# A change to a kernel

A Trainium2 kernel in Tile. Each change is traced through the code before it is run; then its result is given, and at the end why.

## The kernel

This version passes the check below.

~~~python
from contextlib import ExitStack
import concourse.bass as bass
import concourse.tile as tile
from concourse import mybir
from concourse.masks import make_identity
from concourse._compat import with_exitstack
F32 = mybir.dt.float32
AF = mybir.ActivationFunctionType
ALU = mybir.AluOpType
P = 128
LN_EPS = 1e-5
RMS_EPS = 1e-6
@with_exitstack
def tile_gnn_stack(ctx: ExitStack, tc: tile.TileContext, a: dict, out: bass.AP):
    nc = tc.nc
    B, N, D = a["x"].shape
    NC = N // P
    DC = D // P
    HID0 = a["L0_gnn_W1"].shape[1]
    HID3 = a["L3_gnn_W1"].shape[1]
    FC0 = HID0 // P
    FC3 = HID3 // P
    HC = NC // 2
    const = ctx.enter_context(tc.tile_pool(name="const", bufs=1))
    load = ctx.enter_context(tc.tile_pool(name="load", bufs=3))
    work = ctx.enter_context(tc.tile_pool(name="work", bufs=2))
    small = ctx.enter_context(tc.tile_pool(name="small", bufs=4))
    psum = ctx.enter_context(tc.tile_pool(name="psum", bufs=8, space=bass.MemoryType.PSUM))
    def diagonal(adjT):
        flat = adjT.rearrange("p m n -> p (m n)")
        step = N + P
        return [flat[:, m * step : m * step + P] for m in range(NC)]
    def row(name):
        v = a[name]
        t = const.tile([P, v.shape[0]], F32, tag=name, name=name)
        nc.gpsimd.dma_start(t, v.partition_broadcast(P))
        return t
    def col(name):
        v = a[name]
        t = const.tile([P, v.shape[0] // P], F32, tag=name + "_c", name=name + "_c")
        with nc.allow_non_contiguous_dma(reason="a small vector, once"):
            nc.gpsimd.dma_start(t, v.rearrange("(c p) -> p c", p=P))
        return t
    def weight(name):
        w = a[name]
        t = const.tile([P, w.shape[0] // P, w.shape[1]], F32, tag=name, name=name)
        nc.scalar.dma_start(t, w.rearrange("(c p) f -> p c f", p=P))
        return t
    ident = const.tile([P, P], F32, tag="ident", name="ident")
    make_identity(nc, ident)
    ones = const.tile([P, 1], F32, tag="ones", name="ones")
    nc.vector.memset(ones, 1.0)
    mhalf = const.tile([P, 2 * NC], F32, tag="mhalf", name="mhalf")
    nc.vector.memset(mhalf, -0.5)
    eps0 = row("L0_gnn_eps")
    alpha = row("L1_gnn_alpha")
    eps3 = row("L3_gnn_epsilon")
    nalpha = const.tile([P, 1], F32, tag="nalpha", name="nalpha")
    nc.vector.tensor_scalar(nalpha, alpha, -1.0, None, op0=ALU.mult)
    one_eps0 = const.tile([P, 1], F32, tag="one_eps0", name="one_eps0")
    nc.vector.tensor_scalar(one_eps0, eps0, 1.0, None, op0=ALU.add)
    loop0 = const.tile([P, P], F32, tag="loop0", name="loop0")
    nc.vector.tensor_scalar(loop0, ident, one_eps0, None, op0=ALU.mult)
    loop3 = const.tile([P, P], F32, tag="loop3", name="loop3")
    nc.vector.tensor_scalar(loop3, ident, eps3, None, op0=ALU.mult)
    W1_0 = weight("L0_gnn_W1")
    W2_0 = weight("L0_gnn_W2")
    W_1 = weight("L1_gnn_W")
    Wrel = weight("L2_gnn_W_rel")
    Wroot = weight("L2_gnn_W_root")
    W1_3 = weight("L3_gnn_W1")
    W2_3 = weight("L3_gnn_W2")
    b1_0 = col("L0_gnn_b1")
    b2_0 = row("L0_gnn_b2")
    b_1 = row("L1_gnn_b")
    b_2 = row("L2_gnn_b_rel")
    g_2 = col("L2_gnn_ln_gamma")
    be_2 = col("L2_gnn_ln_beta")
    b1_3 = col("L3_gnn_b1")
    w_3 = col("L3_gnn_rms_weight")
    b2_3 = row("L3_gnn_b2")
    columns = [0]
    def bank():
        return psum.tile([P, N], F32, tag="ps", name="ps")
    def bank_tok():
        return psum.tile([P, HC, D], F32, tag="ps", name="pst")
    def mm(o, lhsT, rhs, start, stop):
        nc.tensor.matmul(o, lhsT, rhs, start=start, stop=stop)
        columns[0] += 4 * max(o.shape[-1], P // 2)
    def fold_norm(W, name):
        ps = bank()
        for k in range(DC):
            mm(
                ps[:, 0:D], be_2[:, k : k + 1].to_broadcast([P, P]), W[:, k, :],
                k == 0, k == DC - 1,
            )
        shift = const.tile([P, D], F32, tag=name, name=name)
        nc.vector.tensor_copy(shift, ps[:, 0:D])
        for k in range(DC):
            nc.vector.tensor_scalar(W[:, k, :], W[:, k, :], g_2[:, k : k + 1], None, op0=ALU.mult)
        return shift
    def tok(name, **kw):
        return work.tile([P, NC, D], F32, tag=name, name=name, **kw)
    def feat(name, n=DC, **kw):
        return work.tile([P, n, N], F32, tag=name, name=name, **kw)
    def half(t, h):
        return t[:, h * HC : (h + 1) * HC]
    def aggregate(aT, x, adjT, j):
        ps = bank()
        for m in range(NC):
            mm(ps, x[:, m, j * P : (j + 1) * P], adjT[:, m, :], m == 0, m == NC - 1)
        nc.scalar.activation(aT[:, j, :], ps, AF.Copy)
    def dense_tok(pairs, h):
        ps = bank_tok()
        steps = [(xT, W, k) for xT, W in pairs for k in range(W.shape[1])]
        for i in range(HC):
            c = h * HC + i
            for n, (xT, W, k) in enumerate(steps):
                mm(
                    ps[:, i, :], xT[:, k, c * P : (c + 1) * P], W[:, k, :],
                    n == 0, n == len(steps) - 1,
                )
        return ps
    def dense_feat(xT, W, f0):
        ps = [bank(), bank()]
        for k in range(DC):
            for i in range(2):
                f = f0 + i
                mm(ps[i], W[:, k, f * P : (f + 1) * P], xT[:, k, :], k == 0, k == DC - 1)
        return ps
    def column_sums(t):
        ps = bank()
        for c in range(NC):
            mm(ps[:, c : c + 1], t[:, c * P : (c + 1) * P], ones, True, True)
        return ps[:, 0:NC]
    class Norm:
        def __init__(self, r):
            self.r = r
            self.st = small.tile([P, NC, 6], F32, tag="st", name="st")
            self.mv = small.tile([P, NC, 2], F32, tag="mv", name="mv")
        def half(self, h):
            for c in range(h * HC, (h + 1) * HC):
                nc.vector.bn_stats(self.st[:, c, :], self.r[:, c, :])
                nc.vector.bn_aggr(self.mv[:, c, :], self.st[:, c, :])
        def scales(self, *affine):
            ve = small.tile([P, len(affine) * NC], F32, tag="ve", name="ve")
            for i, (m, add) in enumerate(affine):
                nc.vector.tensor_scalar(
                    ve[:, i * NC : (i + 1) * NC], self.mv[:, :, 1], m, add,
                    op0=ALU.mult, op1=ALU.add,
                )
            return inv_sqrt(ve, "rstd")
        def scaled(self, s, name):
            y = tok(name)
            for c in range(NC):
                nc.vector.tensor_scalar(
                    y[:, c, :], self.r[:, c, :], self.mv[:, c, 0:1], s[:, c : c + 1],
                    op0=ALU.subtract, op1=ALU.mult,
                )
            return y
    def inv_sqrt(ve, name):
        n = ve.shape[1]
        t = small.tile([P, n], F32, tag=name, name=name)
        nc.gpsimd.tensor_tensor(t, ve, mhalf[:, 0:n], op=ALU.pow)
        return t
    def plus_row(x, r, name):
        y = tok(name)
        for h in range(2):
            nc.gpsimd.tensor_add(half(y, h), half(x, h), r.unsqueeze(1).to_broadcast([P, HC, D]))
        return y
    def load_graph(b):
        adjT = load.tile([P, NC, N], F32, tag="adjT", name="adjT")
        x = load.tile([P, NC, D], F32, tag="x", name="x")
        nc.sync.dma_start(x, a["x"][b].rearrange("(p c) d -> p c d", c=NC))
        nc.sync.dma_start(adjT, a["adj"][b])
        return x, adjT
    def prepare(b):
        x, adjT = load_graph(b)
        dg = work.tile([P, NC, P], F32, tag="dg", name="dg")
        loops = diagonal(adjT)
        for m in range(NC):
            nc.gpsimd.tensor_copy(dg[:, m, :], loops[m])
        rows = work.tile([P, N], F32, tag="rows", name="rows")
        nc.gpsimd.tensor_add(rows, adjT[:, 0, :], adjT[:, 1, :])
        for m in range(2, NC):
            nc.gpsimd.tensor_add(rows, rows, adjT[:, m, :])
        for m in range(NC):
            nc.gpsimd.tensor_add(loops[m], dg[:, m, :], loop0)
        return x, adjT, dg, rows, plus_row(x, b2_0, "xb")
    def graph(b, ready, successor):
        x, adjT, dg, rows, xb = ready
        loops = diagonal(adjT)
        aT = feat("aT")
        for j in range(DC):
            aggregate(aT, x, adjT, j)
            yield 0
        for m in range(NC):
            nc.gpsimd.tensor_copy(loops[m], dg[:, m, :])
        h1 = feat("h1", FC0)
        for f0 in range(0, FC0, 2):
            for i, ps in enumerate(dense_feat(aT, W1_0, f0)):
                f = f0 + i
                nc.scalar.activation(h1[:, f, :], ps, AF.Relu, bias=b1_0[:, f : f + 1])
            yield WAIT_COPY if f0 + 2 == FC0 else 0
        norm = Norm(tok("r"))
        for h in range(2):
            ps = dense_tok([(h1, W2_0)], h)
            nc.vector.tensor_add(half(norm.r, h), ps, half(xb, h))
            norm.half(h)
            if h == 0:
                yield 0
        x = norm.scaled(norm.scales((1.0, LN_EPS)), "x1")
        yield WAIT_NORM
        aT = feat("aT")
        aggregate(aT, x, adjT, 0)
        yield 0
        pq = column_sums(rows)
        rs = small.tile([P, NC], F32, tag="rs", name="rs")
        nc.vector.tensor_copy(rs, pq)
        u = tok("u")
        for c in range(NC):
            nc.vector.scalar_tensor_tensor(
                u[:, c, :], shift_rel, rs[:, c : c + 1], shift_2, op0=ALU.mult, op1=ALU.add
            )
        aggregate(aT, x, adjT, 1)
        yield WAIT_COPY
        v = tok("v", bufs=1)
        neg = tok("neg", bufs=1)
        s = tok("s")
        norm = Norm(tok("r"))
        for h in range(2):
            ps = dense_tok([(aT, W_1)], h)
            for i in range(HC):
                c = h * HC + i
                nc.vector.scalar_tensor_tensor(
                    v[:, c, :], b_1, rs[:, c : c + 1], ps[:, i, :], op0=ALU.mult, op1=ALU.add
                )
            nc.scalar.activation(half(neg, h), half(v, h), AF.Relu, scale=-1.0)
            nc.vector.scalar_tensor_tensor(
                half(s, h), half(neg, h), nalpha, half(x, h), op0=ALU.mult, op1=ALU.add
            )
            nc.vector.scalar_tensor_tensor(
                half(norm.r, h), half(v, h), 0.0, half(s, h), op0=ALU.max, op1=ALU.add
            )
            norm.half(h)
        q = norm.scales((1.0 + LN_EPS, LN_EPS * LN_EPS), (0.25, 0.25 * LN_EPS))
        h = norm.scaled(q[:, 0:NC], "x2")
        xx = norm.scaled(q[:, NC : 2 * NC], "xb")
        yield WAIT_NORM2
        aT = feat("aT")
        hT = feat("h1")
        aggregate(aT, h, adjT, 0)
        yield 0
        for j in range(DC):
            ps = bank()
            for c in range(NC):
                nc.tensor.transpose(
                    ps[:, c * P : (c + 1) * P], h[:, c, j * P : (j + 1) * P], ident
                )
                columns[0] += 2 * P
            nc.scalar.activation(hT[:, j, :], ps, AF.Copy)
        aggregate(aT, h, adjT, 1)
        for m in range(NC):
            nc.gpsimd.tensor_add(loops[m], dg[:, m, :], loop3)
        yield WAIT_COPY
        t = tok("s")
        norm = Norm(tok("r"))
        for h in range(2):
            ps = dense_tok([(hT, Wroot), (aT, Wrel)], h)
            nc.vector.tensor_add(half(t, h), ps, half(u, h))
            nc.vector.scalar_tensor_tensor(
                half(norm.r, h), half(t, h), 0.0, half(xx, h), op0=ALU.max, op1=ALU.add
            )
            norm.half(h)
            if h == 0:
                yield 0
        x = norm.scaled(norm.scales((1.0, LN_EPS)), "x1")
        xb = plus_row(x, b2_3, "xb")
        yield WAIT_NORM
        aT = feat("aT")
        for j in range(DC):
            aggregate(aT, x, adjT, j)
            yield 0
        successor()
        hT = feat("hT", FC3)
        acc = work.tile([P, N], F32, tag="acc", name="acc")
        for f0 in range(0, FC3, 2):
            for i, ps in enumerate(dense_feat(aT, W1_3, f0)):
                f = f0 + i
                bias = b1_3[:, f : f + 1]
                nc.vector.tensor_scalar(hT[:, f, :], ps, bias, None, op0=ALU.add)
                if f == 0:
                    nc.scalar.activation(acc, ps, AF.Square, bias=bias)
                else:
                    sq = work.tile([P, N], F32, tag="sq", name="sq", bufs=3)
                    nc.scalar.activation(sq, ps, AF.Square, bias=bias)
                    nc.gpsimd.tensor_add(acc, acc, sq)
            yield WAIT_SQUARES if f0 + 2 == FC3 else 0
        pq = column_sums(acc)
        ve = small.tile([P, NC], F32, tag="ve", name="ve")
        nc.vector.tensor_scalar(ve, pq, 1.0 / HID3, RMS_EPS, op0=ALU.mult, op1=ALU.add)
        rstd = inv_sqrt(ve, "rstd")
        yield WAIT_RMS
        pr = bank()
        for c in range(NC):
            nc.tensor.transpose(
                pr[:, c * P : (c + 1) * P], rstd[:, c : c + 1].to_broadcast([P, P]), ident
            )
            columns[0] += 2 * P
        for f in range(FC3):
            nc.vector.tensor_mul(hT[:, f, :], hT[:, f, :], pr)
            nc.scalar.activation(hT[:, f, :], hT[:, f, :], AF.Silu, scale=w_3[:, f : f + 1])
        yield WAIT_SILU
        norm = Norm(tok("r"))
        for h in range(2):
            ps = dense_tok([(hT, W2_3)], h)
            nc.vector.tensor_add(half(norm.r, h), ps, half(xb, h))
            norm.half(h)
            if h == 0:
                yield 0
        y = norm.scaled(norm.scales((1.0, LN_EPS)), "x2")
        nc.sync.dma_start(out[b].rearrange("(p c) d -> p c d", c=NC), y)
    WAIT_COPY, WAIT_NORM, WAIT_NORM2 = 2000, 11000, 17000
    WAIT_SQUARES, WAIT_RMS, WAIT_SILU = 6000, 5000, 8000
    STREAMS = 2
    prepared = {}
    def prepare_next(b):
        if b < B:
            prepared[b] = prepare(b)
    for b in range(STREAMS):
        prepare_next(b)
    shift_rel = fold_norm(Wrel, "shift_rel")
    shift_2 = fold_norm(Wroot, "shift_2")
    nc.vector.tensor_add(shift_2, shift_2, b_2)
    def stream(first):
        for b in range(first, B, STREAMS):
            for wait in graph(b, prepared.pop(b), lambda: prepare_next(b + STREAMS)):
                yield b, wait
            yield b + STREAMS, 0
    with tc.manual_schedule(engines={mybir.EngineType.PE}):
        columns[0] = 0
        live = [[i, 0, stream(i)] for i in range(STREAMS)]
        while live:
            columns[0] = max(columns[0], min(s[1] for s in live))
            s = min(s for s in live if s[1] <= columns[0])
            try:
                s[0], wait = next(s[2])
                s[1] = columns[0] + wait
            except StopIteration:
                live.remove(s)
_OUT = ((32, 512, 256), "float32")
def kernel(**inputs):
    import numpy as _np
    import concourse.bacc as _bacc
    import concourse.tile as _tile
    from concourse import mybir as _mybir
    from concourse.bass_utils import run_bass_kernel_spmd as _run
    nc = _bacc.Bacc("TRN2", target_bir_lowering=False, num_devices=1)
    arrays, args = {}, {}
    for name, v in inputs.items():
        v = _np.asarray(v)
        if name == "adj":
            b, n, m = v.shape
            v = v.reshape(b, 128, n // 128, 128, m // 128).transpose(0, 3, 4, 2, 1)
            v = v.reshape(b, 128, m // 128, n)
        elif name == "L1_gnn_W":
            v = v.T
        v = _np.ascontiguousarray(v)
        if v.ndim == 0:
            v = v.reshape(1)
        arrays[f"in_{name}_dram"] = v
        args[name] = nc.dram_tensor(
            f"in_{name}_dram", v.shape, _mybir.dt.from_np(v.dtype), kind="ExternalInput"
        ).ap()
    out = nc.dram_tensor(
        "out_0_dram", _OUT[0], _mybir.dt.from_np(_np.dtype(_OUT[1])), kind="ExternalOutput"
    ).ap()
    with _tile.TileContext(nc) as tc:
        tile_gnn_stack(tc, args, out)
    r = _run(nc, [arrays], core_ids=[0])
    return r.results[0]["out_0_dram"]
~~~

## The check

Each version is built for the chip and then run in the instruction-level simulator with its race detector on. The run must end, and the outputs must be finite and agree with the reference within bounds. A version can fail by a data race, a semaphore race, a deadlock, NaN or inf, wrong values, a read of memory that it has not written, or a refusal by the build. The simulator fills memory that was never written with NaN and refuses most reads of bytes that still belong to an earlier tile. Tile gives a tile its slot at its first write; tiles of one tag take their slots in the order in which the code first writes them, while other ready work may be reordered; a deadlock over slots is found when the kernel is built. The race detector takes semaphore waits and drains, with what follows from them, as order. Queue order serves between TensorE's matmuls and transposes, except in the row-tile case below; on another engine it does not order a compute instruction's write after an earlier compute instruction's read, whatever the distance. It also counts as data races, when nothing orders them, two engines on one PSUM bank and 32-partition quadrant, reads included; two matmuls from different row tiles of one tiling mode into one bank and quadrant; and two Pool instructions in which different Q7 cores both read or both write the same 16 partitions, the cores being counted from each operand's start partition. A wait on an engine's compute instruction covers its earlier compute instructions. Most reads of SBUF or PSUM bytes last written under another tensor's name are refused, padding included.

## Change 1, to the kernel above

~~~diff
--- before.py
+++ after.py
@@ -21,8 +21,10 @@
     FC0 = HID0 // P
     FC3 = HID3 // P
     HC = NC // 2
+    STREAMS = 3
+    BUFS = {"xb": STREAMS, "s": 1, "v": 1, "neg": 1}
     const = ctx.enter_context(tc.tile_pool(name="const", bufs=1))
-    load = ctx.enter_context(tc.tile_pool(name="load", bufs=3))
+    load = ctx.enter_context(tc.tile_pool(name="load", bufs=2))
     work = ctx.enter_context(tc.tile_pool(name="work", bufs=2))
     small = ctx.enter_context(tc.tile_pool(name="small", bufs=4))
     psum = ctx.enter_context(tc.tile_pool(name="psum", bufs=8, space=bass.MemoryType.PSUM))
@@ -100,6 +102,7 @@
             nc.vector.tensor_scalar(W[:, k, :], W[:, k, :], g_2[:, k : k + 1], None, op0=ALU.mult)
         return shift
     def tok(name, **kw):
+        kw = {"bufs": BUFS.get(name, 2), **kw}
         return work.tile([P, NC, D], F32, tag=name, name=name, **kw)
     def feat(name, n=DC, **kw):
         return work.tile([P, n, N], F32, tag=name, name=name, **kw)
@@ -169,26 +172,22 @@
             nc.gpsimd.tensor_add(half(y, h), half(x, h), r.unsqueeze(1).to_broadcast([P, HC, D]))
         return y
     def load_graph(b):
-        adjT = load.tile([P, NC, N], F32, tag="adjT", name="adjT")
+        adjT = load.tile([P, NC, N], F32, tag="adjT", name="adjT", bufs=STREAMS + 1)
         x = load.tile([P, NC, D], F32, tag="x", name="x")
         nc.sync.dma_start(x, a["x"][b].rearrange("(p c) d -> p c d", c=NC))
         nc.sync.dma_start(adjT, a["adj"][b])
         return x, adjT
     def prepare(b):
         x, adjT = load_graph(b)
-        dg = work.tile([P, NC, P], F32, tag="dg", name="dg")
+        dg = work.tile([P, NC, P], F32, tag="dg", name="dg", bufs=STREAMS)
         loops = diagonal(adjT)
         for m in range(NC):
             nc.gpsimd.tensor_copy(dg[:, m, :], loops[m])
-        rows = work.tile([P, N], F32, tag="rows", name="rows")
-        nc.gpsimd.tensor_add(rows, adjT[:, 0, :], adjT[:, 1, :])
-        for m in range(2, NC):
-            nc.gpsimd.tensor_add(rows, rows, adjT[:, m, :])
         for m in range(NC):
             nc.gpsimd.tensor_add(loops[m], dg[:, m, :], loop0)
-        return x, adjT, dg, rows, plus_row(x, b2_0, "xb")
+        return x, adjT, dg, plus_row(x, b2_0, "xb")
     def graph(b, ready, successor):
-        x, adjT, dg, rows, xb = ready
+        x, adjT, dg, xb = ready
         loops = diagonal(adjT)
         aT = feat("aT")
         for j in range(DC):
@@ -196,6 +195,10 @@
             yield 0
         for m in range(NC):
             nc.gpsimd.tensor_copy(loops[m], dg[:, m, :])
+        rows = work.tile([P, N], F32, tag="rows", name="rows", bufs=1)
+        nc.gpsimd.tensor_add(rows, adjT[:, 0, :], adjT[:, 1, :])
+        for m in range(2, NC):
+            nc.gpsimd.tensor_add(rows, rows, adjT[:, m, :])
         h1 = feat("h1", FC0)
         for f0 in range(0, FC0, 2):
             for i, ps in enumerate(dense_feat(aT, W1_0, f0)):
@@ -217,15 +220,10 @@
         pq = column_sums(rows)
         rs = small.tile([P, NC], F32, tag="rs", name="rs")
         nc.vector.tensor_copy(rs, pq)
-        u = tok("u")
-        for c in range(NC):
-            nc.vector.scalar_tensor_tensor(
-                u[:, c, :], shift_rel, rs[:, c : c + 1], shift_2, op0=ALU.mult, op1=ALU.add
-            )
         aggregate(aT, x, adjT, 1)
         yield WAIT_COPY
-        v = tok("v", bufs=1)
-        neg = tok("neg", bufs=1)
+        v = tok("v")
+        neg = tok("neg")
         s = tok("s")
         norm = Norm(tok("r"))
         for h in range(2):
@@ -249,6 +247,11 @@
         yield WAIT_NORM2
         aT = feat("aT")
         hT = feat("h1")
+        u = tok("u")
+        for c in range(NC):
+            nc.vector.scalar_tensor_tensor(
+                u[:, c, :], shift_rel, rs[:, c : c + 1], shift_2, op0=ALU.mult, op1=ALU.add
+            )
         aggregate(aT, h, adjT, 0)
         yield 0
         for j in range(DC):
@@ -292,7 +295,7 @@
                 if f == 0:
                     nc.scalar.activation(acc, ps, AF.Square, bias=bias)
                 else:
-                    sq = work.tile([P, N], F32, tag="sq", name="sq", bufs=3)
+                    sq = work.tile([P, N], F32, tag="sq", name="sq", bufs=2)
                     nc.scalar.activation(sq, ps, AF.Square, bias=bias)
                     nc.gpsimd.tensor_add(acc, acc, sq)
             yield WAIT_SQUARES if f0 + 2 == FC3 else 0
@@ -322,7 +325,6 @@
         nc.sync.dma_start(out[b].rearrange("(p c) d -> p c d", c=NC), y)
     WAIT_COPY, WAIT_NORM, WAIT_NORM2 = 2000, 11000, 17000
     WAIT_SQUARES, WAIT_RMS, WAIT_SILU = 6000, 5000, 8000
-    STREAMS = 2
     prepared = {}
     def prepare_next(b):
         if b < B:
~~~

### Trace

1. The diff, in order.
   - `STREAMS` moves to the top and goes from 2 to 3. `BUFS` gives `xb` 3 slots and `s`, `v`, `neg` 1.
   - The `load` pool drops from 3 to 2, so tag `x` has 2 slots. `adjT` gets 4.
   - `tok` takes its bufs from `BUFS`, default 2.
   - `dg` gets 3 slots.
   - `rows` moves from `prepare` into `graph`, after the loops are restored, with bufs=1.
   - `u` moves from layer 1 to the start of layer 2.
   - `sq` goes from 3 to 2.
   - `aT`, `h1`, `hT`, `acc`, `r`, `x1`, `x2`, `u` keep 2 slots, now under three streams.

2. Space. With N=512 and D=256, `adjT` is 8 KiB, and a `tok` tile or `x` is 4 KiB. `dg`, `rows` and `sq` are 2 KiB each.
   - Growth: `adjT` +8, `dg` +2, `xb` +4, which is 14 KiB.
   - Shrinkage: `x` -4, `rows` -2, `s` -4, `sq` -2, which is 12 KiB.
   - Net is +2 KiB per partition. HID0 and HID3 are not printed, so the total cannot be formed. At 512 each it is about 182 KiB of roughly 208.

3. Is `rows` still the unmodified adjacency sum? `prepare` adds `loop0` into `loops[m]` in place. `graph` then does `nc.gpsimd.tensor_copy(loops[m], dg[:, m, :])`, and the new adds follow it. They read the restored diagonals, while `loop3` is added only in layer 2. The value is unchanged. Tile tracks the overlap on `adjT` and orders these accesses.

4. Does `rows` with one slot block? Its last reader is `column_sums(rows)` in layer 1. A following graph's `rows` waits for those matmuls, and that graph needs its own `rows` only in its own layer 1. A lower-numbered graph can write `rows` after a higher one only if it starts later. Streams keep the oldest graph first and `rows` is emitted in layer 0, so an older graph normally emits first. No cycle is shown here.

5. `u` reads `rs`, written in layer 1 by `tensor_copy(rs, pq)`. `small` has 4 slots for `rs`. At most three graphs hold one each, so the longer life fits. `v` and `neg` die inside one piece of code without a yield. Their reads need no later PE work, so one slot serves.

6. `x` with 2 slots and three initial prepares: the load of graph 2 waits for graph 0's layer 0 `aggregate`, which needs only `x` and `adjT` of graph 0. Only PE is under `tc.manual_schedule`, and fold_norm does not need graph 2. This closes.

7. Can `aT` with 2 slots serve three streams? It is allocated before `aggregate` and stays live across `yield 0`. In layers 1 and 2 it also stays live across `yield WAIT_COPY`, until `dense_tok` reads it. PE instructions follow the generator order. That order must be run by hand.

8. Costs in `columns`:
   - an aggregate is 4 x 2048 = 8192;
   - one `dense_feat` is 8192;
   - layer 1 `dense_tok` is 4096 per half, layer 2 is 8192 per half;
   - column sums are 1024.

   With HID0=512 (FC0=4, an assumed size), layer 0 `dense_tok` is 8192 per half. The pick is `min(s for s in live if s[1] <= columns[0])`, so the lowest ready graph runs.

9. First trips.
   - g0 runs layer 0 to 32768 and waits until 34768.
   - g1 takes one aggregate, to 40960. g0 does both `dense_tok` halves, to 57344, and waits until 68344.
   - g1 aggregates to 65536, and one `dense_feat` takes it to 73728.
   - g0 runs its layer 1 aggregates and column sums to 91136. g1's second `dense_feat` ends at 99328.
   - g0's layer 1 `dense_tok` ends at 107520 and it waits until 124520.
   - g1's layer 0 `dense_tok` ends at 123904 and it waits until 134904.

10. Middle trips, counting live `aT`.
    - g2 starts at 123904 and aggregates to 132096. It holds one `aT`.
    - g0 (layer 2) does two aggregates and transposes to 150528 and waits until 152528. It holds the second.
    - g1 (layer 1) aggregates to 158720 and wants a third. Its ACT copy must wait, but PE goes on.
    - g0's layer 2 `dense_tok` runs to 175104 and releases its `aT`, so g1 gets that slot. g0 waits until 186104.
    - g1 does column sums and its second aggregate to 184320 and yields `WAIT_COPY`, until 186320, holding `aT`.
    - g2 does its second aggregate, to 192512, still holding `aT` because its `dense_feat` has not been issued.

11. The next pick at 192512 is g0, layer 3. It allocates `aT` with both slots held, by g1 (layer 1) and g2 (layer 0). Its aggregates fill PSUM, but `nc.scalar.activation(aT[:, j, :], ps, AF.Copy)` has no slot. As the lowest graph with `yield 0`, g0 keeps PE through to `dense_feat(aT, W1_3, 0)`, whose matmuls read that `aT`.

12. What would free a slot? g1's needs `dense_tok([(aT, W_1)], h)`. g2's needs `dense_feat(aT, W1_0, f0)`. Both are later on PE than g0's `dense_feat`, and the order on PE is fixed. So g0's matmul waits for the copy, the copy waits for a release, and the release waits for matmuls behind g0's. Reordering ACT, DVE or Pool does not break this, since the cycle goes through the PE order.

13. Does it hang on the assumed HID0? With FC0=2 the same run lets g2 issue its `dense_feat` before g0's layer 3, so this first meeting passes. Thirty-two graphs shift phase many times, though, and no rule keeps the third stream out. `hT` has the same exposure: 2 slots, held across `WAIT_SQUARES`, `WAIT_RMS` and `WAIT_SILU`. `x1` is held from the end of layer 0 to the layer 1 residual, also with 2 slots.

14. Step 4's `rows` and the single-slot `s`: `t` is live across the `yield 0` between layer 2's halves. A lower graph's layer 1 `s` can wait on it, a further though less certain cycle of the same kind.

15. Weighing: values and operands check out, and Tile orders the moved reads. The slot count of `aT`, which lives across yields, stayed at two while the streams went to three, and a hand run reaches a closed cycle on `aT`. The forecast is a slot deadlock found when the kernel is built, before any data fault could show. The doubt is the unprinted hidden sizes.

Verdict before the run: it deadlocks (chance of passing: 12 in 100).

### Result

The version deadlocked.

~~~text
DeadlockException: Deadlock detected!
Tile x_1323 (needed by I-1324, InstDMACopy from kernel.py::177) is waiting for a slot of tag 'x' (without tag= or offset=, a tile's tag is its name) of pool 'load' (bufs=2); all of that tag's slots are held by x_543, x_917.
Tile aT_529 (needed by I-535, InstActivation from kernel.py::115) is waiting for a slot of tag 'aT' (without tag= or offset=, a tile's tag is its name) of pool 'work' (bufs=2); all of that tag's slots are held by aT_415, aT_457.
Tile adjT_1322 (needed by I-1325, InstDMACopy from kernel.py::178) is waiting for a slot of tag 'adjT' (without tag= or offset=, a tile's tag is its name) of pool 'load' (bufs=4); all of that tag's slots are held by adjT_141, adjT_157, adjT_542, adjT_916.
Tile dg_920 (needed by I-921, InstTensorCopy from kernel.py::185) is waiting for a slot of tag 'dg' (without tag= or offset=, a tile's tag is its name) of pool 'work' (bufs=3); all of that tag's slots are held by dg_145, dg_161, dg_546.
If the tiles on a line above must be live at the same time, raise bufs= for their tag or give some of them another tag.
  line 380, in kernel: with _tile.TileContext(nc) as tc:
~~~

## Trying a fix

Steps 11 and 12 found this: `aT_529` is graph 0's layer 3 tile, and its copy I-535 waits behind `aT_415` (graph 2, layer 0) and `aT_457` (graph 1, layer 1). `aT` needs `STREAMS` slots; `u` and `acc`, never live in two graphs at once, pay for it.

~~~diff
--- before.py
+++ after.py
@@ -23,5 +23,5 @@
     HC = NC // 2
     STREAMS = 3
-    BUFS = {"xb": STREAMS, "s": 1, "v": 1, "neg": 1}
+    BUFS = {"aT": STREAMS, "xb": STREAMS, "s": 1, "v": 1, "neg": 1, "u": 1}
     const = ctx.enter_context(tc.tile_pool(name="const", bufs=1))
     load = ctx.enter_context(tc.tile_pool(name="load", bufs=2))
@@ -106,4 +106,5 @@
         return work.tile([P, NC, D], F32, tag=name, name=name, **kw)
     def feat(name, n=DC, **kw):
+        kw = {"bufs": BUFS.get(name, 2), **kw}
         return work.tile([P, n, N], F32, tag=name, name=name, **kw)
     def half(t, h):
@@ -287,5 +288,5 @@
         successor()
         hT = feat("hT", FC3)
-        acc = work.tile([P, N], F32, tag="acc", name="acc")
+        acc = work.tile([P, N], F32, tag="acc", name="acc", bufs=1)
         for f0 in range(0, FC3, 2):
             for i, ps in enumerate(dense_feat(aT, W1_3, f0)):
~~~

Each stream holds at most one `aT`, so three slots break the cycle. Space: `aT` +4 KiB, `u` -4, `acc` -2, which cancels the change's +2 and returns to the passing kernel's total. A hand run of the PE order with HID0=512 and HID3=1024, which reproduces the message's numbers, repeats every four graphs and keeps `h1`, `x1`, `x2`, `r` at two. `xb` briefly wants a fourth slot, freed in time. The risk is a miscount there. Chance of passing: 84 in 100.

The patched version passed the check.

The patched version passed in the simulator and was not run on a chip. It cures the fault: each stream can hold its own `aT`, and all three streams stay. It gives up the second slots of `u` and `acc`, and any overlap they allowed. No run tested the three edits singly. `xb` still has three slots although `prepare` takes one early; moving that `plus_row` into `graph` would remove its dependence on the order.

## Why change 1 failed

The deciding rule is a slot cycle closed by a fixed PE order: `tc.manual_schedule` keeps matmuls in emission order, so no slot may wait for a matmul queued behind the one that needs it. It comes from the code, and the message confirms it. The `x`, `adjT` and `dg` lines are later prepares behind the stopped PE. Before the change, two streams shared two slots, at most one live `aT` per graph.

On a chip. The build stops while the instructions are being ordered, so no program exists and nothing reaches a chip.

The trace in hindsight. The forecast before the first run was right, by the true cause; steps 10 to 12 decided it. The column values in steps 8 to 10 recount correctly, as do step 2's +14 and -12, and step 13's `FC0=2` remark. Step 11's "Its aggregates fill PSUM" is false if taken as capacity: graph 0's two layer 3 aggregates take two of eight banks.

HID0=512 was an assumption, and the ids from 415 to 457 to 529 support it. Those ids say nothing of HID3, but the later prepares do: counting on with HID3=1024 gives `adjT_916` and `adjT_1322`. Step 2's 182 KiB, which took 512 for both, then becomes about 206.

Step 14's further cycle did not arise: the patched version keeps `s` at one slot and passed. Nor did step 13's exposure of `hT` and `x1`, both still at two slots. In the PE order run by hand, `hT` is live in one graph at a time and `x1` in at most two. That is a property of these sizes and waits, not of the slot counts.

To carry over. When a change adds an interleaved stream under a fixed PE order, count for each shared tag the tiles live across yields against its slots. Then ask whether the matmuls that free a slot are queued behind one that needs it.
